# A change to a kernel

A Trainium2 kernel in raw Bass. Each change is traced through the code before it is run; then its result is given, and at the end why.

## The inputs

From the reference program:

~~~python
kernel_name = 'mk_dlrm_tower_d1_rec_r8_7ae8a9'
~~~

The reference program's inputs, by name, type and shape:

~~~text
dense_ctx: float32 [512, 16]
ids: int32 [512, 26]
tbl_0: float32 [1250, 32]
tbl_1: float32 [1000, 32]
tbl_2: float32 [1000, 32]
tbl_3: float32 [12500, 32]
tbl_4: float32 [12500, 32]
tbl_5: float32 [125000, 32]
tbl_6: float32 [12500, 32]
tbl_7: float32 [125000, 32]
tbl_8: float32 [1250, 32]
tbl_9: float32 [1000, 32]
tbl_10: float32 [1000, 32]
tbl_11: float32 [1000, 32]
tbl_12: float32 [125000, 32]
tbl_13: float32 [125000, 32]
tbl_14: float32 [12500, 32]
tbl_15: float32 [1250, 32]
tbl_16: float32 [1000, 32]
tbl_17: float32 [125000, 32]
tbl_18: float32 [1000, 32]
tbl_19: float32 [1000, 32]
tbl_20: float32 [1000, 32]
tbl_21: float32 [125000, 32]
tbl_22: float32 [12500, 32]
tbl_23: float32 [125000, 32]
tbl_24: float32 [12500, 32]
tbl_25: float32 [12500, 32]
W_top1: float32 [272, 512]
b_top1: float32 [512]
W_top2: float32 [512, 256]
b_top2: float32 [256]
W_top3: float32 [256, 1]
L0_rec_W1: float32 [128, 26, 26]
L0_rec_b1: float32 [128]
L0_rec_W2: float32 [128, 128, 26]
L0_rec_b2: float32 [128]
~~~

## The kernel

This version passes the check below. Parts that the changes do not touch are left out, as marked.

~~~python
import concourse.bass as bass
from concourse import mybir
from contextlib import ExitStack
P = 128
BATCH, FIELDS, EMB, HID = 512, 26, 32, 128
DENSE, TOP1, TOP2 = 16, 512, 256
TILES = BATCH // P
QUADS = P // EMB
STEPS = P // QUADS
def tri(m):
    return m * (m + 1) // 2
A, CUT = 14, 9
NB = FIELDS - A
AA0, BB0 = 1, 1 + tri(CUT)
ROWS0 = BB0 + tri(NB)
MID = tri(A) - tri(CUT)
ROWS1 = MID + A
PAIRS = ROWS0 + ROWS1
HALF = 64
SINGLES0, SINGLES1 = FIELDS + 1, FIELDS - CUT + 1
COLS = FIELDS + 2
SHORT = 5
LONG = SINGLES0 - SHORT
NEW = 6
SLOTS = SINGLES0 + NEW
UPPER = SHORT + NEW
Z1_ONE, Z1_MIX = 0, SLOTS
# ... lines 28 to 36 stand in the diff
VOCAB, WAYS = 1000, 4
VP = VOCAB // (2 * WAYS)
GROUPS = [(0, 9), (9, 14), (21, 26), (16, 21), (14, 16)]
NG = len(GROUPS)
TURN = 4
# ... lines 42 to 47 stand in the diff
    out = []
    if c0 < 15:
        out.append((c0, min(c1, 15), c0 + SLOTS - 15, 0))
    if c1 > 15:
        out.append((max(c0, 15), c1, max(c0, 15) + 7, HALF))
    return out
def program(nc, ids, tables, dense, W1, b1, W2, b2, Wt1, bt1, Wt2, bt2, Wt3, y):
# ... lines 55 to 57 left out
    with ctx:
        def sb(name, shape, dt=f32):
            return ctx.enter_context(nc.sbuf_tensor(name, shape, dt))
        def ps(name):
            return ctx.enter_context(nc.psum_tensor(name, [P, 512], f32))
        def sem(name):
            return ctx.enter_context(nc.semaphore(name))
        zero_one = sb("zero_one", [P, 2])
        idx = sb("idx", [P, TILES, FIELDS], i32)
# ... lines 67 to 74 stand in the diff
                  region1[:, STEPS * PAIRS:STEPS * PAIRS + DIAG].rearrange(
                      "p (s q j) -> p s q j", j=COLS, q=QUADS)]
        region2 = sb("region2", [P, WSLOTS * P])
        w2 = region2[:, 0:HID * FIELDS].rearrange("p (i j) -> p i j", j=FIELDS)
        WT = region2[:, :].rearrange("p (s h) -> p s h", h=P)
        region4 = sb("region4", [P, WSLOTS * P])
        wsym = region4[:, :].rearrange("p (s r) -> p s r", r=P)
# ... lines 82 to 84 left out
        w2T = region3[:, 0:FIELDS * P].rearrange("p (j h) -> p j h", h=P)
        T = region3[:, :].rearrange("p (i s n) -> p i s n", i=2, n=P)
        upper = SLOTS * P
        table = region3[:, upper:upper + NL * 2 * WAYS * EMB].rearrange("p (i g c) -> p i g c", i=NL, g=2)
# ... lines 89 to 94 left out
        over = sb("over", [P, TILES, NL], bf16)
        way = sb("way", [P, TILES, NL])
        which = sb("which", [P, TILES, NL, WAYS])
        count_i = sb("count_i", [P, 2 + WAYS], i32)
        count = sb("count", [P, 2 + WAYS])
        ident_b = sb("ident_b", [P, P], bf16)
        L = sb("L", [P, NB + 1, P])
# ... lines 102 to 107 stand in the diff
        wt2 = sb("wt2", [P, TOP1 // P, TOP2])
        wt3 = sb("wt3", [P, TOP2 // P])
        bias = sb("bias", [P, 8])
        bias_k = sb("bias_k", [P, 2])
# ... lines 112 to 131 stand in the diff
            sem, ("over_done", "hot_ready", "look_done", "chosen_ready", "rows_ready"))
# ... lines 133 to 142 stand in the diff
        t_done = [sem("t0_done"), sem("t1_done")]
        t_saved = [sem("t0_saved"), sem("t1_saved")]
        mix_in = [sem(f"mix_in{t}") for t in range(TILES)]
        z1_done, z2_done, z_saved = map(sem, ("z1_done", "z2_done", "z_saved"))
        h1_done, h1_saved, h2_done, h2_saved, y_done, y_saved = map(
            sem, ("h1_done", "h1_saved", "h2_done", "h2_saved", "y_done", "y_saved"))
        h1_saved_dve, h2_saved_dve = sem("h1_saved_dve"), sem("h2_saved_dve")
# ... lines 150 to 156 stand in the diff
        def f_count(j):
            return FIELDS - j
        def h1_sum(c):
            bank = (p_h1, p_w)[c // 2]
            return bank[:, c % 2 * P:(c % 2 + 1) * P]
        def h2_sum(c):
            return p_x[:, P:2 * P] if c == 0 else p_z2[:, P:2 * P]
        def gathered(g):
            return [f for f in range(*GROUPS[g]) if f not in LOOKUPS]
        def columns(k):
            return slice(k * TURN * QUADS, (k + 1) * TURN * QUADS)
# ... lines 168 to 179 stand in the diff
            sp.dma_start(wt3[:, :], Wt3.rearrange("(c p) o -> p (c o)", p=P),
                         allow_slow_non_contiguous=True).then_inc(top_in, 16)
            for t in range(TILES):
                sp.wait_ge(t_saved[1], TURNS * (t + 1))
                if t:
                    sp.wait_ge(z1_done, t)
                for part, (c0, c1) in enumerate(MIX):
                    sp.dma_start(gmix[0:(c1 - c0) * A, part, :],
# ... lines 188 to 194 stand in the diff
        def _(pool):
            nc.gpsimd.memset(ident[:, :], 0.0).then_inc(ident_zero, 1)
            pool.wait_ge(ident_zero, 1)
            nc.gpsimd.affine_select(out=ident[:, :], in_=ident[:, :], compare_op=ALU.not_equal, fill=1.0,
# ... lines 199 to 205 stand in the diff
                    for f in gathered(g):
                        pool.indirect_dma_start(
                            rows[:, t, f * EMB:(f + 1) * EMB], None, tables[f],
                            bass.IndirectOffsetOnAxis(ap=idx[:, t, f:f + 1], axis=0),
                        ).then_inc(field_in[t][g], 16)
# ... lines 211 to 224 stand in the diff
            nc.scalar.copy(pairs[0][:, :, 0], zero_one[:, 1:2].to_broadcast([P, STEPS]))
            act.wait_ge(diag0_zero, 1)
            for q in range(QUADS):
                part = slice(q * EMB, (q + 1) * EMB)
                last = nc.scalar.copy(e_diag[0][part, :, q, 0:COLS:COLS - 1],
                                      zero_one[part, 1:2].unsqueeze(2).to_broadcast([EMB, STEPS, 2]))
            last.then_inc(static_ready[0], 1)
            def spread(t, g):
                f0, f1 = GROUPS[g]
                act.wait_ge(et_ready, NG * t + g + 1)
                if g == 0:
                    if t < 2:
                        act.wait_ge(static_ready[t], 1)
                    else:
                        act.wait_ge(t_done[1], TURNS * (t - 1))
                if f0 < A:
                    nc.scalar.copy(pairs[t % 2][:, :, ROWS0 + MID + f0:ROWS0 + MID + f1], eT[:, :, f0:f1])
                for q in range(QUADS):
                    part = slice(q * EMB, (q + 1) * EMB)
                    last = nc.scalar.copy(e_diag[t % 2][part, :, q, slot(f0):slot(f1)], eT[part, :, f0:f1])
                last.then_inc(diag_ready, 1)
            def save_first(t, k):
                n, bank = TURNS * t + k, p_t[0][k % 2]
# ... lines 248 to 252 left out
                nc.scalar.copy(T[0:HALF, t % 2, LONG:SINGLES0, cols].rearrange("p s (b q) -> p s b q", q=QUADS),
                               sums[0:HALF, LONG:SINGLES0, :, :]).then_inc(t_saved[0], 1)
            def save_z(t):
                act.wait_ge(bias_ready, 1)
# ... lines 257 to 259 left out
                nc.scalar.activation(z[:, 1, :], p_z2[:, 0:P], ACT.Identity, bias=bias_k[:, 1:2]).then_inc(z_saved, 1)
                act.wait_ge(z1_done, t + 1)
                nc.scalar.activation(z[:, 0, :], p_x[:, 0:P], ACT.Identity, bias=bias_k[:, 0:1]).then_inc(z_saved, 1)
# ... lines 263 to 271 left out
            def save_h2(t):
                act.wait_ge(h2_done, t + 1)
                if t:
                    act.wait_ge(y_done, t)
                for c in range(TOP2 // P // (2 if t == LAST else 1)):
                    last = nc.scalar.activation(h2[:, c, :], h2_sum(c), ACT.Relu, bias=bias[:, 6 + c:7 + c])
# ... lines 278 to 301 stand in the diff
                nc.scalar.copy(w2T[:, j0:j1, :],
                               p_w2[i % 4][:, 0:n * P].rearrange("p (j h) -> p j h", h=P)).then_inc(w2t_saved, 1)
# ... lines 304 to 337 stand in the diff
                bank = p_t[1][k % 2]
                cols = columns(k)
                sums = bank[:, 0:TURN * SINGLES1 * QUADS].rearrange("p (b q s) -> p s b q", b=TURN, q=QUADS)
                engine_copy(L[0:ROWS1, :, cols].rearrange("p s (b q) -> p s b q", q=QUADS),
                            sums[0:ROWS1, A - CUT:SINGLES1, :, :])
                engine_copy(T[0:HALF, t % 2, SINGLES0:SLOTS, cols].rearrange("p s (b q) -> p s b q", q=QUADS),
                            sums[0:HALF, 0:NEW, :, :])
                return engine_copy(T[HALF:P, t % 2, LONG:SLOTS, cols].rearrange("p s (b q) -> p s b q", q=QUADS),
                                   sums[0:HALF, NEW:NEW + UPPER, :, :])
            for k in range(TURNS):
                save_first(0, k)
                act.wait_ge(t_done[1], k + 1)
                save_second(0, k, nc.scalar.copy).then_inc(t_saved[1], 1)
            for i in range(0, WT_BANKS, 2):
                n = min(4, WSLOTS - 4 * i)
                act.wait_ge(wt_done, i + 1)
                nc.scalar.copy(WT[0:ROWS0, 4 * i:4 * i + n, :],
                               p_wt[0][0:ROWS0, 0:n * P].rearrange("p (s h) -> p s h", h=P)).then_inc(wt_saved[0], 1)
            for t in range(1, TILES):
# ... lines 357 to 362 left out
                for k in range(TURNS):
                    save_first(t, k)
            save_z(LAST)
            save_h1(LAST)
            save_h2(LAST)
            save_y(LAST)
        @block.vector
# ... lines 370 to 376 stand in the diff
            nc.vector.tensor_copy(count[:, :], count_i[:, :]).then_inc(count_ready, 1)
            def statics(n):
                nc.vector.memset(e_diag[n][:, :, :, :], 0.0).then_inc(diag_zero[n], 1)
                nc.vector.memset(pairs[n][:, :, 0:1], 1.0)
                dve.wait_ge(diag_zero[n], 1)
                for q in range(QUADS):
                    last = nc.vector.memset(e_diag[n][q * EMB:(q + 1) * EMB, :, q, 0:COLS:COLS - 1], 1.0)
                last.then_inc(static_ready[n], 1)
            def split_rows():
                dve.wait_ge(ids_in, 16)
# ... lines 387 to 393 left out
                nc.vector.tensor_copy(over[:, :, :], over_i[:, :, :]).then_inc(over_ready, 1)
# ... lines 395 to 402 left out
            def one_hot(t):
                dve.wait_ge(over_done, t + 1)
                if t >= 2:
                    dve.wait_ge(look_done, t - 1)
                for g in (0, 1):
                    nc.vector.tensor_scalar(hot[0:VP, t % 2, g, :], p_over[t][0:VP, 0:NL * P],
                                            count[0:VP, g:g + 1], None, ALU.is_equal).then_inc(hot_ready, 1)
            def choose(t):
                dve.wait_ge(look_done, t + 1)
                if t:
                    dve.wait_ge(rows_ready, t)
                nc.vector.tensor_tensor(
                    chosen[:, :, :, :].rearrange("p i c k -> p (i c) k"),
                    p_rows[t][:, 0:NL * WAYS * EMB].rearrange("p (ic k) -> p ic k", k=EMB),
                    which[:, t, :, :].rearrange("p i c -> p (i c)").unsqueeze(2).to_broadcast([P, NL * WAYS, EMB]),
                    ALU.mult).then_inc(chosen_ready, 1)
                dve.wait_ge(chosen_ready, t + 1)
                for i in range(LOOK):
                    f = FIRST + STRIDE * i
                    last = nc.vector.tensor_reduce(
                        rows[:, t, f * EMB:(f + RUN) * EMB].rearrange("p (f k) -> p f k", k=EMB),
                        chosen[:, RUN * i:RUN * (i + 1), :, :].rearrange("p i c k -> p i k c"),
                        mybir.AxisListType.X, ALU.add)
# ... lines 426 to 452 stand in the diff
                if t and g == 0:
                    dve.wait_ge(diag_ready, NG * t)
# ... lines 455 to 544 stand in the diff
                nc.vector.tensor_copy(WT[0:ROWS0, 4 * i:4 * i + n, :],
                                      p_wt[1][0:ROWS0, 0:n * P].rearrange("p (s h) -> p s h", h=P)
                                      ).then_inc(wt_saved[1], 1)
            def save_second(t, k):
                bank = p_t[1][k % 2]
                cols = columns(k)
                dve.wait_ge(t_done[1], TURNS * t + k + 1)
                sums = bank[:, 0:TURN * SINGLES1 * QUADS].rearrange("p (b q s) -> p s b q", b=TURN, q=QUADS)
                nc.vector.tensor_copy(L[0:ROWS1, :, cols].rearrange("p s (b q) -> p s b q", q=QUADS),
                                      sums[0:ROWS1, A - CUT:SINGLES1, :, :])
                nc.vector.tensor_copy(T[0:HALF, t % 2, SINGLES0:SLOTS, cols].rearrange("p s (b q) -> p s b q", q=QUADS),
                                      sums[0:HALF, 0:NEW, :, :])
                nc.vector.tensor_copy(T[HALF:P, t % 2, LONG:SLOTS, cols].rearrange("p s (b q) -> p s b q", q=QUADS),
# ... lines 558 to 564 stand in the diff
            dve.wait_ge(h2_done, LAST)
            dve.wait_ge(h1_done, 2 * TILES)
            for c in (2, 3):
                nc.vector.tensor_scalar(h1[:, c, :], h1_sum(c), bias[:, 2 + c:3 + c], 0.0, ALU.add, ALU.max
                                        ).then_inc(h1_saved_dve, 1)
            dve.wait_ge(h2_done, TILES)
            dve.wait_ge(y_done, LAST)
            nc.vector.tensor_scalar(h2[:, 1, :], h2_sum(1), bias[:, 7:8], 0.0, ALU.add, ALU.max).then_inc(h2_saved_dve, 1)
        @block.tensor
        def _(pe):
            def spread_over(t):
                for i in range(NL):
                    last = nc.tensor.matmul(p_over[t][0:VP, i * P:(i + 1) * P],
                                            over[:, t, i:i + 1].to_broadcast([P, VP]), ident_b[:, :],
                                            start=True, stop=True)
# ... lines 580 to 597 stand in the diff
                if i >= 4:
                    pe.wait_ge(w2t_saved, i - 3)
                for j in range(j0, j1):
                    last = nc.tensor.transpose(p_w2[i % 4][:, (j - j0) * P:(j - j0 + 1) * P], w2[:, :, j], ident[:, :])
                last.then_inc(w2t_done, 1)
            pe.wait_ge(dense_in, 16)
            pe.wait_ge(w2t_saved, 4)
            for t in range(TILES):
                last = nc.tensor.matmul(p_x[0:DENSE, t * P:(t + 1) * P], dense_rows[:, t, :], ident[:, :],
# ... lines 607 to 630 stand in the diff
                    pe.wait_ge(t_saved[0], n - 1)
                for b in range(TURN):
                    s, w = k * TURN + b, SINGLES0 * QUADS
                    last = nc.tensor.matmul(
                        p_t[0][k % 2][0:ROWS0, b * w:(b + 1) * w].rearrange("p (q j) -> p q j", q=QUADS), pairs[t % 2][:, s, 0:ROWS0],
                        e_diag[t % 2][:, s, :, 0:SINGLES0], start=True, stop=True)
                last.then_inc(t_done[0], 1)
                if n >= 2:
                    pe.wait_ge(t_saved[1], n - 1)
                for b in range(TURN):
                    s, w = k * TURN + b, SINGLES1 * QUADS
                    last = nc.tensor.matmul(
                        p_t[1][k % 2][0:ROWS1, b * w:(b + 1) * w].rearrange("p (q j) -> p q j", q=QUADS), pairs[t % 2][:, s, ROWS0:PAIRS],
                        e_diag[t % 2][:, s, :, slot(CUT):COLS], start=True, stop=True)
                last.then_inc(t_done[1], 1)
            def turns(t):
                pe.wait_ge(pairs_ready, NG * (t + 1))
                pe.wait_ge(diag_ready, NG * (t + 1))
                for k in range(TURNS):
                    turn(t, k)
# ... lines 651 to 661 left out
            def z_sums(t):
                for chunk in (0, 1):
                    pe.wait_ge(t_saved[chunk], TURNS * (t + 1))
                if t:
                    pe.wait_ge(y_saved, t)
# ... lines 667 to 691 left out
            def y_sums(t):
                for k in range(TOP2 // P):
                    if t == LAST and k:
                        pe.wait_ge(h2_saved_dve, 1)
                    else:
                        pe.wait_ge(h2_saved, t + 1)
                    last = nc.tensor.matmul(p_x[0:1, 0:P], wt3[:, k:k + 1], h2[:, k, :],
# ... lines 699 to 706 stand in the diff
                if i >= 2:
                    pe.wait_ge(wt_saved[i % 2], i // 2)
                for s in range(4 * i, min(4 * i + 4, WSLOTS)):
                    last = nc.tensor.transpose(p_wt[i % 2][0:ROWS0, (s % 4) * P:(s % 4 + 1) * P],
                                               wsym[:, s, 0:ROWS0], ident[:, :])
# ... lines 712 to 715 left out
            pe.wait_ge(dense_saved, 1)
# ... lines 717 to 740 left out
~~~

## The check

Each version is built for the chip and then run in the instruction-level simulator with its race detector on. The run must end, and the outputs must be finite and agree with the reference within bounds. A version can fail by a data race, a semaphore race, a deadlock, NaN or inf, wrong values, a read of memory that it has not written, or a refusal by the build. The simulator fills memory that was never written with NaN and refuses most reads of bytes that still belong to an earlier tile.

## Change 1, to the kernel above

~~~diff
--- before.py
+++ after.py
@@ -28,9 +28,16 @@
 WSLOTS = SLOTS + 2
 MIX = [(A, A + 8), (A + 8, FIELDS)]
 MIX_ROWS = [8 * A, (NB - 8) * A + MID]
-BBS = A * FIELDS
-ONES = BBS + NB * NB
-FW = ONES + 1
+TOP = FIELDS - SHORT
+BELOW = TOP - A
+NM = A - CUT
+MM, LM = ROWS0, ROWS0 + tri(NM)
+XU = ROWS0 + MID
+SQ = XU + NB * A
+TRI = SQ + SHORT * BELOW
+FW0, FW = SQ, TRI + tri(BELOW)
+HIGH = BB0 + tri(SHORT)
+KEPT = BB0
 FIRST, STRIDE, LOOK, RUN = 1, 9, 2, 2
 LOOKUPS = [FIRST + STRIDE * i + r for i in range(LOOK) for r in range(RUN)]
 NL = len(LOOKUPS)
@@ -42,6 +49,8 @@
 TURNS = STEPS // TURN
 def bb_row(z):
     return BB0 + tri(FIELDS - 1 - z)
+def mm_row(m):
+    return tri(NM) - tri(A - m)
 def slot(f):
     return f + 1
 def mid_cols(c0, c1):
@@ -67,8 +76,9 @@
         rows = sb("rows", [P, TILES, FIELDS * EMB])
         eT = sb("eT", [P, STEPS, FIELDS])
         DIAG = STEPS * COLS * QUADS
-        region1 = sb("region1", [P, max(FIELDS * FW, STEPS * PAIRS + DIAG)])
-        F = region1[:, 0:FIELDS * FW].rearrange("p (j n) -> p j n", n=FW)
+        FK = FW - KEPT
+        region1 = sb("region1", [P, max(FIELDS * FK, STEPS * PAIRS + DIAG)])
+        F = region1[:, 0:FIELDS * FK].rearrange("p (j n) -> p j n", n=FK)
         pairs = [sb("pairs", [P, STEPS, PAIRS])[:, :, :],
                  region1[:, 0:STEPS * PAIRS].rearrange("p (s r) -> p s r", r=PAIRS)]
         e_diag = [sb("e_diag", [P, STEPS, QUADS, COLS])[:, :, :, :],
@@ -102,6 +112,7 @@
         gmix = sb("gmix", [P, 2, P])
         w1 = sb("w1", [P, FIELDS, FIELDS])
         S = sb("S", [P, FW])
+        pair_sum = sb("pair_sum", [P, FIELDS, FIELDS])
         ident = sb("ident", [P, P])
         wt1 = sb("wt1", [P, 2, TOP1])
         wt1d = sb("wt1d", [DENSE, TOP1])
@@ -112,20 +123,20 @@
         dense_rows = sb("dense_rows", [P, TILES, DENSE])
         denseT = sb("denseT", [DENSE, TILES, STEPS, QUADS])
         z = sb("z", [P, 2, P])
-        yrow = sb("yrow", [1, TILES, QUADS, STEPS])
+        yrow = sb("yrow", [1, QUADS, STEPS, TILES])
         p_t = [[ps("p_t00"), ps("p_t01")], [ps("p_t10"), ps("p_t11")]]
         p_z2, p_h1, p_x, p_w = ps("p_z2"), ps("p_h1"), ps("p_x"), ps("p_w")
         p_w2 = [p_t[0][0], p_t[0][1], p_w, p_x]
         p_f = [p_t[1][0], p_t[1][1], p_z2, p_h1]
         p_wt = [p_w, p_x]
-        p_over, p_rows = [p_t[1][0], p_z2, p_w, p_x], [p_t[1][1], p_h1, p_t[0][0], p_t[0][1]]
+        p_over, p_rows = [p_t[0][0], p_w, p_x, p_w], [p_t[0][1], p_z2, p_h1, p_z2]
         ids_in, w1_in, w2_in, b1_in, small_in, dense_in, top_in = map(
             sem, ("ids_in", "w1_in", "w2_in", "b1_in", "small_in", "dense_in", "top_in"))
         field_in = [[sem(f"field_in{t}_{g}") for g in range(NG)] for t in range(TILES)]
         ident_zero, ident_ready = sem("ident_zero"), sem("ident_ready")
         diag_zero = [sem("diag_zero0"), sem("diag_zero1")]
         static_ready = [sem("static_ready0"), sem("static_ready1")]
-        table_in, wsym_zero, wsym_zero_pool = sem("table_in"), sem("wsym_zero"), sem("wsym_zero_pool")
+        table_in, wsym_zero = sem("table_in"), sem("wsym_zero")
         count_made, count_ready, split, way_ready, over_ready, which_ready, ident_b_ready = map(
             sem, ("count_made", "count_ready", "split", "way_ready", "over_ready", "which_ready", "ident_b_ready"))
         over_done, hot_ready, look_done, chosen_ready, rows_ready = map(
@@ -133,10 +144,10 @@
         constants, diag0_zero = sem("constants"), sem("diag0_zero")
         dense_t, dense_saved = sem("dense_t"), sem("dense_saved")
         w2t_done, w2t_saved = sem("w2t_done"), sem("w2t_saved")
-        s_sum, s_ready = sem("s_sum"), sem("s_ready")
+        s_sum, s_diag, s_ready, s_ready_dve = sem("s_sum"), sem("s_diag"), sem("s_ready"), sem("s_ready_dve")
         f_done, f_saved = sem("f_done"), sem("f_saved")
-        wsym_part, wsym_base, wsym_z1, wsym_ready = map(
-            sem, ("wsym_part", "wsym_base", "wsym_z1", "wsym_ready"))
+        high_two, mid_first, high_first, low_first, wsym_z1, wsym_ready = map(
+            sem, ("high_two", "mid_first", "high_first", "low_first", "wsym_z1", "wsym_ready"))
         wt_done = sem("wt_done")
         wt_saved = [sem("wt_saved_act"), sem("wt_saved_dve")]
         et_ready, pairs_ready, diag_ready = map(sem, ("et_ready", "pairs_ready", "diag_ready"))
@@ -150,7 +161,6 @@
         bias_ready, out_done = sem("bias_ready"), sem("out_done")
         W2T = [(max(c - 4, 0), c) for c in range(FIELDS, 0, -4)]
         WT_BANKS = -(-WSLOTS // 4)
-        CLEAR = 20
         SMALL = 4
         MOVES = 3
         LAST = TILES - 1
@@ -168,12 +178,16 @@
         block = ctx.enter_context(nc.Block())
         @block.sync
         def _(sp):
-            sp.dma_start(idx[:, :, :], ids.rearrange("(t p) f -> p t f", p=P)).then_inc(ids_in, 16)
-            for i, f in enumerate(LOOKUPS):
-                sp.dma_start(table[0:VP, i, :, :], tables[f].rearrange("(p g c) k -> p g (c k)", g=2, c=WAYS)
-                              ).then_inc(table_in, 16)
+            sp.dma_start(idx[:, :, :], ids.rearrange("(p t) f -> p t f", t=TILES)).then_inc(ids_in, 16)
             sp.dma_start(region2[:, 0:HID * FIELDS], W2.rearrange("h i j -> h (i j)")).then_inc(w2_in, 16)
             sp.wait_ge(w2_in, 16)
+            sp.wait_ge(table_in, 16 * NL)
+            sp.dma_start(bias[:, 0:1], b1.unsqueeze(1), allow_slow_non_contiguous=True).then_inc(small_in, 16)
+            sp.dma_start(bias[:, 1:2], b2.unsqueeze(1), allow_slow_non_contiguous=True).then_inc(small_in, 16)
+            sp.dma_start(bias[:, 2:6], bt1.rearrange("(c p) -> p c", p=P),
+                         allow_slow_non_contiguous=True).then_inc(small_in, 16)
+            sp.dma_start(bias[:, 6:8], bt2.rearrange("(c p) -> p c", p=P),
+                         allow_slow_non_contiguous=True).then_inc(small_in, 16)
             sp.dma_start(wt1[:, :, :], Wt1[0:2 * P, :].rearrange("(c p) n -> p c n", p=P)).then_inc(top_in, 16)
             sp.dma_start(wt1d[:, :], Wt1[2 * P:2 * P + DENSE, :]).then_inc(top_in, 16)
             sp.dma_start(wt2[:, :, :], Wt2.rearrange("(c p) n -> p c n", p=P)).then_inc(top_in, 16)
@@ -188,7 +202,7 @@
                                  L[MID:ROWS1, c0 - A:c1 - A, :]).then_inc(mix_in[t], 16)
                 sp.dma_start(gmix[MIX_ROWS[1] - MID:MIX_ROWS[1], 1, :], L[0:MID, NB, :]).then_inc(mix_in[t], 16)
             sp.wait_ge(y_saved, TILES)
-            sp.dma_start(y.rearrange("b o -> o b"), yrow[:, :, :, :].rearrange("o t q s -> o (t q s)")
+            sp.dma_start(y.rearrange("b o -> o b"), yrow[:, :, :, :].rearrange("o q s t -> o (q s t)")
                          ).then_inc(out_done, 16)
             sp.wait_ge(out_done, 16)
         @block.gpsimd
@@ -199,7 +213,6 @@
                                     base=0, pattern=[[-1, P]], channel_multiplier=1).then_inc(ident_ready, 1)
             nc.gpsimd.iota(count_i[:, 0:2], [[1, 2]], base=0, channel_multiplier=2).then_inc(count_made, 1)
             nc.gpsimd.iota(count_i[:, 2:2 + WAYS], [[1, WAYS]], base=0, channel_multiplier=0).then_inc(count_made, 1)
-            nc.gpsimd.memset(wsym[:, CLEAR:WSLOTS, :], 0.0).then_inc(wsym_zero_pool, 1)
             pool.wait_ge(ids_in, 16)
             for t in range(TILES):
                 for g in range(NG):
@@ -211,14 +224,11 @@
         @block.scalar
         def _(act):
             act.dma_start(w1[:, :, :], W1).then_inc(w1_in, 16)
-            act.dma_start(S[:, ONES:FW], b1.unsqueeze(1), allow_slow_non_contiguous=True).then_inc(b1_in, 16)
-            act.dma_start(bias[:, 0:1], b1.unsqueeze(1), allow_slow_non_contiguous=True).then_inc(small_in, 16)
-            act.dma_start(bias[:, 1:2], b2.unsqueeze(1), allow_slow_non_contiguous=True).then_inc(small_in, 16)
-            act.dma_start(bias[:, 2:6], bt1.rearrange("(c p) -> p c", p=P),
-                         allow_slow_non_contiguous=True).then_inc(small_in, 16)
-            act.dma_start(bias[:, 6:8], bt2.rearrange("(c p) -> p c", p=P),
-                         allow_slow_non_contiguous=True).then_inc(small_in, 16)
-            act.dma_start(dense_rows[:, :, :], dense.rearrange("(t p) d -> p t d", p=P)).then_inc(dense_in, 16)
+            act.dma_start(S[:, 0:1], b1.unsqueeze(1), allow_slow_non_contiguous=True).then_inc(b1_in, 16)
+            for i, f in enumerate(LOOKUPS):
+                act.dma_start(table[0:VP, i, :, :], tables[f].rearrange("(p g c) k -> p g (c k)", g=2, c=WAYS)
+                              ).then_inc(table_in, 16)
+            act.dma_start(dense_rows[:, :, :], dense.rearrange("(p t) d -> p t d", t=TILES)).then_inc(dense_in, 16)
             act.wait_ge(constants, 2)
             nc.scalar.copy(e_diag[0][:, :, :, :].rearrange("p s q j -> p (s q j)"),
                            zero_one[:, 0:1].to_broadcast([P, DIAG])).then_inc(diag0_zero, 1)
@@ -278,24 +288,14 @@
                 last.then_inc(h2_saved, 1)
             def save_y(t):
                 act.wait_ge(y_done, t + 1)
-                nc.scalar.copy(yrow[0:1, t, :, :], p_x[0:1, 0:P].rearrange("o (s q) -> o q s", q=QUADS)).then_inc(y_saved, 1)
-            def pair_weights(s, r, col, n):
-                return nc.scalar.copy(wsym[:, s, r:r + n], S[:, col:col + n])
-            z1_copies = (
-                [(Z1_ONE, AA0 + tri(b), FIELDS * b, b + 1) for b in range(CUT)]
-                + [(Z1_ONE, bb_row(f), BBS + (f - A) * (NB + 1), FIELDS - f) for f in range(A, FIELDS)]
-                + [(Z1_MIX + 1, MIX_ROWS[1] - MID + tri(b) - tri(CUT), FIELDS * b, b + 1) for b in range(CUT, A)])
-            act.wait_ge(wsym_zero, 1)
-            act.wait_ge(wsym_zero_pool, 1)
-            act.wait_ge(s_ready, 1)
-            for args in z1_copies:
-                pair_weights(*args)
-            for part in (0, 1):
-                c0, c1 = MIX[part]
-                last = nc.scalar.copy(
-                    wsym[:, Z1_MIX + part, 0:(c1 - c0) * A].rearrange("p (a c) -> p a c", c=c1 - c0),
-                    S[:, 0:BBS].rearrange("p (a c) -> p a c", c=FIELDS)[:, :, c0:c1])
-            last.then_inc(wsym_z1, 1)
+                nc.scalar.copy(yrow[0:1, :, :, t], p_x[0:1, 0:P].rearrange("o (s q) -> o q s", q=QUADS)).then_inc(y_saved, 1)
+            act.wait_ge(s_diag, 1)
+            for b in range(CUT):
+                nc.scalar.copy(S[:, AA0 + tri(b):AA0 + tri(b) + b + 1], pair_sum[:, b, 0:b + 1])
+            for m in range(CUT, A):
+                nc.scalar.copy(S[:, MM + mm_row(m):MM + mm_row(m) + A - m], pair_sum[:, m, m:A])
+            nc.scalar.copy(S[:, LM:XU].rearrange("p (m l) -> p m l", l=CUT), pair_sum[:, CUT:A, 0:CUT])
+            nc.scalar.copy(S[:, XU:SQ].rearrange("p (u a) -> p u a", a=A), pair_sum[:, A:FIELDS, 0:A]).then_inc(s_ready, 1)
             for i, (j0, j1) in enumerate(W2T):
                 n = j1 - j0
                 act.wait_ge(w2t_done, i + 1)
@@ -304,34 +304,37 @@
             act.wait_ge(dense_t, 1)
             nc.scalar.copy(denseT[0:DENSE, :, :, :],
                            p_x[0:DENSE, :].rearrange("d (t q s) -> d t s q", t=TILES, q=QUADS)).then_inc(dense_saved, 1)
-            def base_weights(j):
-                if j < A:
-                    if j < CUT:
-                        dst = wsym[:, slot(j), AA0 + tri(j):AA0 + tri(j) + j + 1]
-                    else:
-                        (_, _, s, half), = mid_cols(j, j + 1)
-                        r = half + tri(j) - tri(CUT)
-                        dst = wsym[:, s, r:r + j + 1]
-                    nc.scalar.copy(dst, F[:, j, FIELDS * j:FIELDS * j + j + 1])
-                else:
-                    nc.scalar.copy(wsym[:, slot(0):slot(A), bb_row(j)], F[:, j, j:BBS:FIELDS])
-                    nc.scalar.copy(wsym[:, slot(A):slot(j + 1), bb_row(j)],
-                                   F[:, j, BBS + j - A:BBS + (j - A) * (NB + 1) + 1:NB])
+            def z1_weights():
+                act.wait_ge(s_ready, 1)
+                act.wait_ge(s_ready_dve, 1)
+                nc.scalar.copy(wsym[:, Z1_ONE, 1:ROWS0], S[:, 1:ROWS0])
+                for part, (c0, c1) in enumerate(MIX):
+                    nc.scalar.copy(
+                        wsym[:, Z1_MIX + part, 0:(c1 - c0) * A].rearrange("p (a c) -> p a c", c=c1 - c0),
+                        S[:, XU:SQ].rearrange("p (u a) -> p a u", a=A)[:, :, c0 - A:c1 - A])
+                nc.scalar.copy(wsym[:, Z1_MIX + 1, MIX_ROWS[1] - MID:MIX_ROWS[1]], S[:, MM:XU]).then_inc(wsym_z1, 1)
+            def save_f(j):
+                bank = p_f[f_count(j + 1) % 4]
+                act.wait_ge(f_done, f_count(j))
+                own = BB0 if j < A else ROWS0 if j < TOP else HIGH
+                nc.scalar.copy(wsym[:, slot(j), 0:own], bank[:, 0:own])
+                if j >= CUT:
+                    (_, _, s, half), = mid_cols(j, j + 1)
+                    nc.scalar.copy(wsym[:, s, half:half + MID], bank[:, MM:XU])
+                if j >= A:
+                    nc.scalar.copy(wsym[:, slot(0):slot(A), bb_row(j)], bank[:, XU + (j - A) * A:XU + (j - A + 1) * A])
+                c0, c1 = (KEPT if j < A else XU), (FW if j >= TOP else FW0)
+                nc.scalar.copy(F[:, j, c0 - KEPT:c1 - KEPT], bank[:, c0:c1]).then_inc(f_saved, 1)
             for j in reversed(range(FIELDS)):
-                act.wait_ge(f_done, f_count(j))
-                nc.scalar.copy(F[:, j, :], p_f[f_count(j + 1) % 4][:, 0:FW]).then_inc(f_saved, 1)
-                if j < FIELDS - 1:
-                    act.wait_ge(f_saved, f_count(j + 1))
-                    base_weights(j + 1)
+                save_f(j)
                 if j == 20:
+                    z1_weights()
+                if j == 17:
                     spread(0, 0)
-                if j == 13:
+                if j == 9:
                     spread(0, 1)
-                if j == 6:
+                if j == 3:
                     spread(0, 2)
-            act.wait_ge(f_saved, FIELDS)
-            base_weights(0)
-            nc.scalar.copy(wsym[:, slot(0):slot(FIELDS), 0], F[:, :, ONES]).then_inc(wsym_base, 1)
             spread(0, 3)
             spread(0, 4)
             def save_second(t, k, engine_copy):
@@ -370,7 +373,9 @@
         def _(dve):
             nc.vector.memset(zero_one[:, 0:1], 0.0).then_inc(constants, 1)
             nc.vector.memset(zero_one[:, 1:2], 1.0).then_inc(constants, 1)
-            nc.vector.memset(wsym[:, 0:CLEAR, :], 0.0).then_inc(wsym_zero, 1)
+            nc.vector.memset(wsym[:, Z1_ONE, 0:1], 0.0)
+            nc.vector.memset(wsym[:, slot(TOP):SINGLES0, HIGH:HALF], 0.0)
+            nc.vector.memset(wsym[:, SINGLES0:SLOTS, MID:HALF], 0.0).then_inc(wsym_zero, 1)
             dve.wait_ge(ident_ready, 1)
             nc.vector.tensor_copy(ident_b[:, :], ident[:, :]).then_inc(ident_b_ready, 1)
             dve.wait_ge(count_made, 2)
@@ -426,27 +431,23 @@
                 last.then_inc(rows_ready, 1)
             def first_weights():
                 dve.wait_ge(w1_in, 16)
-                nc.vector.tensor_tensor(
-                    S[:, 0:BBS].rearrange("p (a c) -> p a c", c=FIELDS), w1[:, 0:A, :],
-                    w1[:, :, 0:A].rearrange("p c a -> p a c"), ALU.add)
-                nc.vector.tensor_tensor(
-                    S[:, BBS:ONES].rearrange("p (m l) -> p m l", l=NB), w1[:, A:FIELDS, A:FIELDS],
-                    w1[:, A:FIELDS, A:FIELDS].rearrange("p l m -> p m l"), ALU.add).then_inc(s_sum, 1)
+                nc.vector.tensor_tensor(pair_sum[:, :, :], w1[:, :, :], w1[:, :, :].rearrange("p l m -> p m l"), ALU.add
+                                        ).then_inc(s_sum, 1)
                 dve.wait_ge(s_sum, 1)
-                w1f = w1[:, :, :].rearrange("p l m -> p (l m)")
-                nc.vector.tensor_copy(S[:, 0:BBS:FIELDS + 1], w1f[:, 0:BBS:FIELDS + 1])
-                nc.vector.tensor_copy(S[:, BBS:ONES:NB + 1],
-                                      w1f[:, A * (FIELDS + 1)::FIELDS + 1]).then_inc(s_ready, 1)
+                nc.vector.tensor_copy(pair_sum[:, :, :].rearrange("p l m -> p (l m)")[:, ::FIELDS + 1],
+                                      w1[:, :, :].rearrange("p l m -> p (l m)")[:, ::FIELDS + 1]).then_inc(s_diag, 1)
+                dve.wait_ge(s_diag, 1)
+                for u in range(A, FIELDS):
+                    nc.vector.tensor_copy(S[:, bb_row(u):bb_row(u) + FIELDS - u], pair_sum[:, u, u:FIELDS])
+                nc.vector.tensor_copy(S[:, SQ:TRI].rearrange("p (x u) -> p x u", u=BELOW), pair_sum[:, TOP:FIELDS, A:TOP])
+                for y in range(A, TOP):
+                    last = nc.vector.tensor_copy(S[:, TRI + tri(y - A):TRI + tri(y - A) + y - A + 1],
+                                                 pair_sum[:, y, A:y + 1])
+                last.then_inc(s_ready_dve, 1)
+            first_weights()
             split_rows()
             dve.wait_ge(which_ready, 1)
-            one_hot(0)
-            one_hot(1)
-            first_weights()
-            choose(0)
-            choose(1)
-            dve.wait_ge(small_in, 16 * SMALL)
-            nc.vector.tensor_scalar(bias_k[:, :], bias[:, 0:2], float(EMB), None, ALU.mult).then_inc(bias_ready, 1)
-            def group(t, g):
+            def rows_to_columns(t, g):
                 f0, f1 = GROUPS[g]
                 dve.wait_ge(field_in[t][g], 16 * len(gathered(g)))
                 dve.wait_ge(rows_ready, t + 1)
@@ -455,90 +456,137 @@
                 nc.vector.transpose(eT[:, :, f0:f1].rearrange("p b f -> p f b"),
                                     rows[:, t, f0 * EMB:f1 * EMB].rearrange("p (f k) -> p f k", k=EMB)
                                     ).then_inc(et_ready, 1)
+            def products(t, g):
+                f0, f1 = GROUPS[g]
                 dve.wait_ge(et_ready, NG * t + g + 1)
                 if t >= 2 and g == 0:
                     dve.wait_ge(t_done[1], TURNS * (t - 1))
                 for m in range(f0, f1) if f0 < A else reversed(range(f0, f1)):
-                    if m < A:
-                        r, a0, a1 = (AA0 + tri(m) if m < CUT else ROWS0 + tri(m) - tri(CUT)), 0, m + 1
+                    if m < CUT:
+                        parts = [(AA0 + tri(m), 0, m + 1)]
+                    elif m < A:
+                        parts = [(MM + mm_row(m), m, A), (LM + (m - CUT) * CUT, 0, CUT)]
                     else:
-                        r, a0, a1 = bb_row(m), m, FIELDS
-                    last = nc.vector.tensor_tensor(
-                        pairs[t % 2][:, :, r:r + a1 - a0], eT[:, :, a0:a1],
-                        eT[:, :, m:m + 1].to_broadcast([P, STEPS, a1 - a0]), ALU.mult)
+                        parts = [(bb_row(m), m, FIELDS)]
+                    for r, a0, a1 in parts:
+                        last = nc.vector.tensor_tensor(
+                            pairs[t % 2][:, :, r:r + a1 - a0], eT[:, :, a0:a1],
+                            eT[:, :, m:m + 1].to_broadcast([P, STEPS, a1 - a0]), ALU.mult)
                 last.then_inc(pairs_ready, 1)
-            def low_rows(b, c0, c1):
-                if b < CUT:
-                    r = AA0 + tri(b)
-                    return [(c0, c1, wsym[:, slot(c0):slot(c1), r:r + b + 1])]
-                r = tri(b) - tri(CUT)
-                return [(a, e, wsym[:, s:s + e - a, half + r:half + r + b + 1]) for a, e, s, half in mid_cols(c0, c1)]
-            def sum_two_high(m):
-                ys = slice(bb_row(m) + 1, bb_row(m) + FIELDS - m)
-                nc.vector.tensor_tensor(
-                    wsym[:, slot(0):slot(A), ys],
-                    F[:, m, 0:BBS].rearrange("p (c y) -> p c y", y=FIELDS)[:, :, m + 1:FIELDS],
-                    F[:, m + 1:FIELDS, m:BBS:FIELDS].rearrange("p y c -> p c y"), ALU.add)
-                n = m - A + 1
+            def group(t, g):
+                rows_to_columns(t, g)
+                products(t, g)
+            def f_of(j0, j1, c0, c1):
+                return F[:, j0:j1, c0 - KEPT:c1 - KEPT]
+            def x_of(j0, j1):
+                return f_of(j0, j1, XU, SQ).rearrange("p j (u a) -> p j u a", a=A)
+            def add(dst, src):
+                return nc.vector.tensor_tensor(dst, dst, src, ALU.add)
+            def high_pairs(m):
+                dve.wait_ge(f_saved, f_count(m))
                 return nc.vector.tensor_tensor(
-                    wsym[:, slot(A):slot(m + 1), ys],
-                    F[:, m, BBS:BBS + n * NB].rearrange("p (c y) -> p c y", y=NB)[:, :, m + 1 - A:NB],
-                    F[:, m + 1:FIELDS, BBS + m - A:BBS + m - A + (n - 1) * NB + 1:NB].rearrange("p y c -> p c y"), ALU.add)
-            def add_third_high(m, low):
-                ys = slice(bb_row(m), bb_row(m) + FIELDS - m)
-                c0, c1 = (0, A) if low else (A, m)
-                dst = wsym[:, slot(c0):slot(c1), ys]
-                col = BBS + (m - A) * (NB + 1)
-                return nc.vector.tensor_tensor(dst, dst, F[:, c0:c1, col:col + FIELDS - m], ALU.add)
-            def sum_two_low(b):
-                for c0, c1, dst in low_rows(b, b + 1, FIELDS):
-                    last = nc.vector.tensor_tensor(
-                        dst, F[:, c0:c1, FIELDS * b:FIELDS * b + b + 1],
-                        F[:, b, 0:(b + 1) * FIELDS].rearrange("p (a c) -> p c a", c=FIELDS)[:, c0:c1, :], ALU.add)
+                    wsym[:, slot(0):slot(A), bb_row(m) + 1:bb_row(m) + FIELDS - m],
+                    x_of(m, m + 1)[:, 0, m + 1 - A:NB, :].rearrange("p y a -> p a y"),
+                    x_of(m + 1, FIELDS)[:, :, m - A, :].rearrange("p y a -> p a y"), ALU.add).then_inc(high_two, 1)
+            def top_fields():
+                dve.wait_ge(f_saved, f_count(A))
+                square = f_of(TOP, FIELDS, SQ, TRI).rearrange("p j (x z) -> p j x z", z=BELOW)
+                for j in range(TOP, FIELDS):
+                    last = add(wsym[:, slot(A):slot(TOP), bb_row(j):bb_row(j) + FIELDS - j],
+                               square[:, j - TOP, j - TOP:SHORT, :].rearrange("p x z -> p z x"))
+                for y in range(A, TOP):
+                    r = bb_row(y) - y
+                    c = TRI + tri(y - A)
+                    last = add(wsym[:, slot(A):slot(y + 1), r + TOP:r + FIELDS],
+                               f_of(TOP, FIELDS, c, c + y - A + 1).rearrange("p j z -> p z j"))
+                last.then_inc(high_first, 1)
+            def top_pairs():
+                dve.wait_ge(high_first, 1)
+                square = f_of(TOP, FIELDS, SQ, TRI).rearrange("p j (x z) -> p j x z", z=BELOW)
+                for y in range(TOP, FIELDS - 1):
+                    add(wsym[:, slot(A):slot(TOP), bb_row(y) + 1:bb_row(y) + FIELDS - y],
+                        square[:, y + 1 - TOP:SHORT, y - TOP, :].rearrange("p j z -> p z j"))
+            def high_slots(c0, c1, row, n):
+                return [(slice(u0 - A, u1 - A), wsym[:, s:s + u1 - u0, half + row:half + row + n])
+                        for u0, u1, s, half in mid_cols(c0, c1)]
+            def middle_low(fields):
+                for us, dst in high_slots(A, FIELDS, LM - MM, NM * CUT):
+                    if fields == "middle":
+                        src = x_of(CUT, A)[:, :, us, 0:CUT].rearrange("p m u l -> p u m l")
+                    else:
+                        src = x_of(0, CUT)[:, :, us, CUT:A].rearrange("p l u m -> p u m l")
+                    last = add(dst.rearrange("p u (m l) -> p u m l", l=CUT), src)
                 return last
-            def add_third_low(b):
-                for c0, c1, dst in low_rows(b, b, FIELDS):
-                    dst = dst[:, :, 0:b]
-                    last = nc.vector.tensor_tensor(
-                        dst, dst, F[:, 0:b, FIELDS * b + c0:FIELDS * b + c1].rearrange("p a c -> p c a"), ALU.add)
+            def middle_first():
+                dve.wait_ge(f_saved, f_count(CUT))
+                for m in range(CUT, A):
+                    for us, dst in high_slots(A, FIELDS, mm_row(m), A - m):
+                        add(dst, x_of(m, m + 1)[:, 0, us, m:A])
+                middle_low("middle").then_inc(mid_first, 1)
+            def middle_second():
+                dve.wait_ge(mid_first, 1)
+                for m in range(CUT, A - 1):
+                    for us, dst in high_slots(A, FIELDS, mm_row(m) + 1, A - 1 - m):
+                        add(dst, x_of(m + 1, A)[:, :, us, m].rearrange("p m u -> p u m"))
+            def low_pairs_first(b0, b1):
+                dve.wait_ge(f_saved, f_count(b0))
+                for b in reversed(range(b0, b1)):
+                    rows_b = slice(AA0 + tri(b), AA0 + tri(b) + b + 1)
+                    add(wsym[:, slot(A):slot(FIELDS), rows_b], x_of(b, b + 1)[:, 0, :, 0:b + 1])
+                    last = add(wsym[:, slot(CUT):slot(A), rows_b],
+                               f_of(b, b + 1, LM, XU)[:, 0, :].rearrange("p (m l) -> p m l", l=CUT)[:, :, 0:b + 1])
                 return last
-            def two_high(m0, m1):
-                for m in reversed(range(m0, m1)):
-                    dve.wait_ge(f_saved, f_count(m))
-                    sum_two_high(m)
-            def two_low(b0, b1):
-                for b in reversed(range(b0, b1)):
-                    dve.wait_ge(f_saved, f_count(b))
-                    last = sum_two_low(b)
-                return last
+            def low_pairs_second():
+                for b in range(1, CUT):
+                    rows_b = slice(AA0 + tri(b), AA0 + tri(b) + b)
+                    add(wsym[:, slot(A):slot(FIELDS), rows_b], x_of(0, b)[:, :, :, b].rearrange("p a u -> p u a"))
+                    add(wsym[:, slot(CUT):slot(A), rows_b],
+                        f_of(0, b, LM, XU).rearrange("p a (m l) -> p m a l", l=CUT)[:, :, :, b])
+            def low_of_middle_pairs():
+                for m in range(CUT, A):
+                    (_, _, s, half), = mid_cols(m, m + 1)
+                    r = half + LM - MM + (m - CUT) * CUT
+                    add(wsym[:, s, r:half + MID].rearrange("p (m l) -> p m l", l=CUT),
+                        f_of(0, CUT, MM + mm_row(m), MM + mm_row(m) + A - m).rearrange("p l m -> p m l"))
+            def own_high_rows(a0, a1):
+                dve.wait_ge(f_saved, f_count(a0))
+                add(wsym[:, slot(a0):slot(a1), BB0:ROWS0], f_of(a0, a1, BB0, ROWS0))
             dve.wait_ge(wsym_zero, 1)
-            dve.wait_ge(wsym_zero_pool, 1)
+            dve.wait_ge(s_ready, 1)
+            for m in reversed(range(20, FIELDS - 1)):
+                high_pairs(m)
+            one_hot(0)
+            for m in reversed(range(A, 20)):
+                high_pairs(m)
+            choose(0)
             group(0, 0)
-            two_high(21, FIELDS - 1)
-            one_hot(2)
-            one_hot(3)
-            two_high(19, 21)
+            top_fields()
             group(0, 1)
-            two_high(A, 19)
-            choose(2)
-            choose(3)
+            top_pairs()
+            middle_first()
+            dve.wait_ge(high_two, NB - 1)
+            own_high_rows(CUT, A)
+            middle_second()
             group(0, 2)
-            two_low(8, A)
+            low_pairs_first(4, CUT)
             group(0, 3)
-            two_low(3, 8)
+            low_pairs_first(0, 4).then_inc(low_first, 1)
             group(0, 4)
-            two_low(0, 3).then_inc(wsym_part, 1)
-            dve.wait_ge(wsym_part, 1)
-            dve.wait_ge(wsym_base, 1)
-            for m in range(A, FIELDS):
-                add_third_high(m, True)
-                if m > A:
-                    add_third_high(m, False)
-            for b in range(1, A):
-                last = add_third_low(b)
-            last.then_inc(wsym_ready, 1)
+            dve.wait_ge(low_first, 1)
+            low_pairs_second()
+            own_high_rows(0, CUT)
+            low_of_middle_pairs()
+            middle_low("low").then_inc(wsym_ready, 1)
+            one_hot(1)
             dve.wait_ge(wsym_ready, 1)
             statics(1)
+            choose(1)
+            one_hot(2)
+            choose(2)
+            one_hot(3)
+            choose(3)
+            dve.wait_ge(small_in, 16 * SMALL)
+            nc.vector.tensor_scalar(bias_k[:, :], bias[:, 0:2], float(EMB), None, ALU.mult).then_inc(bias_ready, 1)
             for i in range(1, WT_BANKS, 2):
                 n = min(4, WSLOTS - 4 * i)
                 dve.wait_ge(wt_done, i + 1)
@@ -558,7 +606,9 @@
                                       sums[0:HALF, NEW:NEW + UPPER, :, :]).then_inc(t_saved[1], 1)
             for t in range(1, TILES):
                 for g in range(NG):
-                    group(t, g)
+                    rows_to_columns(t, g)
+                for g in range(NG):
+                    products(t, g)
                 dve.wait_ge(mix_in[t - 1], 16 * MOVES)
                 for k in range(TURNS):
                     save_second(t, k)
@@ -580,18 +630,13 @@
                 last.then_inc(over_done, 1)
             def look_up(t):
                 pe.wait_ge(hot_ready, 2 * (t + 1))
+                if t == LAST:
+                    pe.wait_ge(chosen_ready, t - 1)
                 for i in range(NL):
                     for g in (0, 1):
                         last = nc.tensor.matmul(p_rows[t][:, i * P:(i + 1) * P], hot[0:VP, t % 2, g, i * P:(i + 1) * P],
                                                 table[0:VP, i, g, :], start=(g == 0), stop=(g == 1))
                 last.then_inc(look_done, 1)
-            pe.wait_ge(ident_b_ready, 1)
-            pe.wait_ge(over_ready, 1)
-            spread_over(0)
-            spread_over(1)
-            pe.wait_ge(table_in, 16 * NL)
-            look_up(0)
-            look_up(1)
             pe.wait_ge(ident_ready, 1)
             pe.wait_ge(w2_in, 16)
             for i, (j0, j1) in enumerate(W2T):
@@ -607,24 +652,25 @@
                                         start=True, stop=True)
             last.then_inc(dense_t, 1)
             pe.wait_ge(s_ready, 1)
+            pe.wait_ge(s_ready_dve, 1)
             pe.wait_ge(b1_in, 16)
-            pe.wait_ge(hot_ready, 2 * 2)
             for i, (j0, j1) in enumerate(W2T):
                 pe.wait_ge(w2t_saved, i + 1)
                 for j in reversed(range(j0, j1)):
                     n = f_count(j + 1)
-                    if n in (1, 3):
-                        pe.wait_ge(chosen_ready, 1 + n // 2)
                     if n >= 4:
                         pe.wait_ge(f_saved, n - 3)
-                    nc.tensor.matmul(p_f[n % 4][:, 0:FW], w2T[:, j, :], S[:, :], start=True, stop=True).then_inc(f_done, 1)
+                    width = FW if j >= TOP else FW0
+                    nc.tensor.matmul(p_f[n % 4][:, 0:width], w2T[:, j, :], S[:, 0:width], start=True, stop=True
+                                     ).then_inc(f_done, 1)
                 if i == 1:
                     pe.wait_ge(w2t_saved, len(W2T))
-                    pe.wait_ge(dense_saved, 1)
-                    spread_over(2)
-                    spread_over(3)
-                if i in (2, 3):
-                    look_up(i)
+                    pe.wait_ge(ident_b_ready, 1)
+                    pe.wait_ge(over_ready, 1)
+                    spread_over(0)
+                if i == 2:
+                    pe.wait_ge(table_in, 16 * NL)
+                    look_up(0)
             def turn(t, k):
                 n = TURNS * t + k
                 if n >= 2:
@@ -699,8 +745,17 @@
                                             start=(k == 0), stop=(k == TOP2 // P - 1))
                 last.then_inc(y_done, 1)
             pe.wait_ge(f_saved, FIELDS)
+            pe.wait_ge(dense_saved, 1)
+            pe.wait_ge(pairs_ready, NG)
+            pe.wait_ge(diag_ready, NG)
+            between = {0: (1, spread_over), 2: (1, look_up), 3: (2, spread_over), 4: (2, look_up),
+                       5: (3, spread_over), 7: (3, look_up)}
+            for k in range(TURNS):
+                turn(0, k)
+                if k in between:
+                    t, step = between[k]
+                    step(t)
             pe.wait_ge(rows_ready, TILES)
-            turns(0)
             pe.wait_ge(wsym_ready, 1)
             pe.wait_ge(wsym_z1, 1)
             for i in range(WT_BANKS):
~~~

### Trace

1. The diff, in order.
- Constants: new column map for `S` (`MM, LM, XU, SQ, TRI, FW0, FW, HIGH, KEPT`), and `mm_row`.
- `region1`/`F` shrink to `FK` columns per field; `pair_sum` is new; `yrow` is reordered.
- Banks of `p_over` and `p_rows` change.
- Semaphores: `wsym_zero_pool`, `wsym_part` and `wsym_base` go; `s_diag`, `s_ready_dve`, `high_two`, `mid_first`, `high_first` and `low_first` come.
- sync: ids become `(p t)`, the small DMAs move here, and y becomes `(q s t)`.
- gpsimd: the memset of `wsym[:, CLEAR:WSLOTS, :]` goes.
- scalar: b1 goes to `S[:, 0:1]`, table loads arrive, `S` is partly built here; `save_f`, `z1_weights` and new places for `spread`.
- vector: three small memsets, new `first_weights`, split `group`, new accumulation helpers, new order.
- tensor: `spread_over`/`look_up` are moved between the f matmuls and turns; matmul widths are 415 or 352.

2. Constants. tri(9)=45, tri(12)=78, so BB0=46, ROWS0=124, MID=60, PAIRS=198. MM=124, LM=139, XU=184, SQ=352, TRI=387, FW=415, HIGH=61, FK=369. One f matmul gives 415 fp32 columns, inside the 512 of a bank. `region1` takes max(26*369=9594, 6336+3584=9920), down from 13234; `pair_sum` adds 676 floats, so SBUF use falls.

3. Batch order. Row b=4p+t, and p=32q+s. `yrow[0:1, :, :, t]` receives `"o (s q) -> o q s"` and leaves as `(q s t)`, index (32q+s)*4+t. Ids and dense rows use the same map. The three agree.

4. Does every part of `S` have a writer before PE reads it? Column 0 is the b1 DMA, gated by `b1_in`. ACT writes 1:46, 124:139, 139:184 and 184:352, then raises `s_ready`. DVE writes 46:124 (`bb_row(25)`=46 to `bb_row(14)`=112 plus 12), 352:387 and 387:415, then raises `s_ready_dve`. PE waits for all three. The diagonal copy follows `s_sum`, and both readers wait for `s_diag`. Closed.

5. Are the columns kept in `F` enough? For j<14 `save_f` keeps 46:352; for 14..20 it keeps 184:352; for 21..25 it keeps 184:415. `own_high_rows` and the LM and MM reads use j<14; the `SQ`/`TRI` reads use `f_of(TOP, FIELDS, ...)`; `x_of` needs only 184:352. All reads are covered.

6. Is a product lost in the new routing? For high j≥21, a pair (x,z) goes from SQ to slot(z), row (j,x): `top_fields` takes x≥j, `top_pairs` takes x<j. A TRI pair (y,z) goes to slot(z), row (y,j). For slots 22..26 the rows 0:61 come from `own=HIGH`, 61:64 from a memset, and 64:124 from the middle rows of fields 15..19. No term is missing there.

7. ACT no longer waits for `wsym_zero`. The memsets touch slot 0 row 0, slots 22..26 rows 61:64 and slots 27..32 rows 60:64. ACT writes slot 0 rows 1:124, rows 0:61 and 64:124, and rows 0:60 and 64:124. The sets are disjoint.

8. The removed pool memset also covered slots 33 and 34. `z1_weights` writes slot 33 rows 0:112 and slot 34 rows 0:56 and 56:116. The transpose loop reads `wsym[:, s, 0:ROWS0]`, rows 0:124, for s up to 34. Rows 112:124 of slot 33 and 116:124 of slot 34 have no printed writer. That is a read of unwritten bytes, if the run gets that far.

9. Do the engines reach that point? ACT loop: `for j in reversed(range(FIELDS)): save_f(j)`. Each `save_f` raises `f_saved` once. After j=25 it is 1, after j=20 it is 6, and after j=17 it is 9. At j=20 `z1_weights` waits for `s_ready` and `s_ready_dve`, both met by step 4. At j=17 comes `spread(0, 0)`, whose first instruction is `act.wait_ge(et_ready, NG * t + g + 1)`, that is `et_ready >= 1`.

10. Who raises `et_ready`? Only the `nc.vector.transpose` in `rows_to_columns`, called first in `group(0, 0)`. DVE order before it: `high_pairs` for m=24..20, `one_hot(0)`, `high_pairs` for m=19..14, `choose(0)`, then `group(0, 0)`. `high_pairs(m)` begins with `dve.wait_ge(f_saved, f_count(m))`. The values are m=24: 2; m=20: 6; m=19: 7; m=18: 8; m=17: 9; m=16: 10; m=14: 12.

11. Can another path raise `f_saved` to 10? Its increment stands only at the end of `save_f`, on ACT. The tenth belongs to j=16, after `spread(0, 0)` in ACT's stream. ACT waits for `et_ready` 1, held behind DVE's `high_pairs(16)`; DVE waits for `f_saved` 10, held behind ACT's `spread(0, 0)`. The Trainium skill says the engines have their own instruction streams and synchronize only through semaphores, with ScalarE and VectorE queues strict FIFO; neither can skip its wait. This is a cycle on every schedule.

12. Does PE stop either engine sooner? `one_hot(0)` needs `over_done` 1. PE issues `spread_over(0)` after i=1, whose matmuls reach n=7 and need `f_saved` 4. That is met. For i=2, n=8..11 need at most `f_saved` 8, also met with ACT at 9. So `look_up(0)` can run, but `choose(0)` is behind `high_pairs(14)`. PE cannot free ACT.

13. Later DVE order. `own_high_rows(CUT, A)` waits for `high_two` 11, matching eleven calls; `middle_second`, `top_pairs` and `low_pairs_second` each have their own wait on the first additions. These are sound but not reached.

14. Weighing. The cycle of steps 9 to 11 is certain and comes before any transpose of `wsym`, which needs `wsym_ready`. The unwritten rows of step 8 come second. The forecast is a hang: ACT at `et_ready` 1, DVE at `f_saved` 10 with the value at 9.

Verdict before the run: it deadlocks (chance of passing: 2 in 100).

### Result

The version deadlocked.

~~~text
DeadlockException: Deadlock detected!
simulate(): machine quiescent with 23 timeline(s) still parked — deadlock:
  Core 0: ACT waits for DVE, DVE waits for ACT.
  Core 0: ACT is stuck at I-462 (EventSemaphore, just before kernel.py:251): et_ready (Sem168) is 0 and must be >= 1. DVE I-924 (StreamTranspose, kernel.py:456) would add 1, but comes 7 instructions after I-912, where DVE is stuck; 19 more instruction
~~~

## Trying a fix

Steps 9 to 11 found this cycle: ACT's I-462 wants `et_ready` 1, in `spread(0, 0)` at j=17; DVE is stuck at I-912, seven instructions before I-924. The message is cut there. `spread(0, 0)` has to follow `save_f(14)`; step 8's gaps need zeros too.

~~~diff
--- before.py
+++ after.py
@@ -330,5 +330,5 @@
                 if j == 20:
                     z1_weights()
-                if j == 17:
+                if j == 14:
                     spread(0, 0)
                 if j == 9:
@@ -376,4 +376,6 @@
             nc.vector.memset(wsym[:, Z1_ONE, 0:1], 0.0)
             nc.vector.memset(wsym[:, slot(TOP):SINGLES0, HIGH:HALF], 0.0)
+            nc.vector.memset(wsym[:, Z1_MIX, MIX_ROWS[0]:ROWS0], 0.0)
+            nc.vector.memset(wsym[:, Z1_MIX + 1, MIX_ROWS[1]:ROWS0], 0.0)
             nc.vector.memset(wsym[:, SINGLES0:SLOTS, MID:HALF], 0.0).then_inc(wsym_zero, 1)
             dve.wait_ge(ident_ready, 1)
~~~

After `save_f(14)` `f_saved` is 12, the most DVE asks for before `group(0, 0)`; `look_up(0)` needs only 8. The spreads at j=9 and j=3 follow counts 17 and 23, where DVE needs at most 12 and 17. The new memsets touch rows 112:124 and 116:124, which ACT never writes, and reach PE through `wsym_ready`. No space is added. The risk left is a second fault in the turns or in left-out lines. Chance of passing: 82 in 100.

The patched version passed the check.

The pass confirms that with `if j == 14:` the circular wait is gone, and that the sums agree within the bounds. The patched version was not run on a chip. The move cures the fault at the earliest j that works. It gives up `spread(0, 0)` between `save_f(17)` and `save_f(16)`, so ACT's saves for j=16 to 14 now come first. No run tried the move without the two memsets, so "need zeros too" is not proven.

## Why change 1 failed

The deciding rule is that ACT may block on DVE only after it has raised `f_saved` as far as DVE needs before the awaited transpose. The largest such need is 12, at `high_pairs(14)`, and 12 is the value after `save_f(14)`. The rule comes from the code's counts.

The earlier kernel called `spread(0, 0)` at j=20, but its DVE ran `group(0, 0)` before `two_high(21, FIELDS - 1)`, so no `f_saved` wait stood before the transpose. A chip would hang too: the Trainium skill's page on debugging hangs lists an unsatisfiable set of semaphore waits as a cause.

The trace in hindsight. The forecast was right, and by the real cause. Steps 9 to 11 decided it, and step 12 correctly ruled out PE as a way out.

Step 8's second fault, rows 112:124 of slot 33 and 116:124 of slot 34 unwritten, was not reached in the first run, since the deadlock came first. The patched version does not have it: two memsets clear exactly those rows. No run reached the transposes without them, so whether the check would have refused that read is not shown. The runs do not test the column routing of steps 5 and 6 on its own; the pass agrees with it.

To carry over. When waits on a progress counter are moved ahead of the work that the engine raising the counter awaits, compare the counter's value at that engine's blocking wait with the largest value needed before the awaited increment; here 9 stood against 12.
